# A change to a kernel

A Trainium2 kernel in raw Bass. Each change is traced through the code before it is run; then its result is given, and at the end why.

## The inputs

From the reference program:

~~~python
kernel_name = 'mk_decoder_postln_d1_seqx_r4_87b41d'
~~~

The reference program's inputs, by name, type and shape:

~~~text
x: float32 [32, 128, 256]
ctx_1024: float32 [32, 128, 256]
L0_attn_qkv_weights: float32 [256, 768]
L0_xattn_Wq: float32 [256, 256]
L0_xattn_Wk: float32 [256, 256]
L0_xattn_Wv: float32 [256, 256]
L0_ffn_gate_w: float32 [256, 8]
L0_ffn_gate_b: float32 [8]
L0_ffn_sw1: float32 [1, 256, 512]
L0_ffn_sb1: float32 [1, 512]
L0_ffn_sw2: float32 [1, 256, 256]
L0_ffn_sb2: float32 [1, 256]
L0_ffn_rw1: float32 [8, 256, 512]
L0_ffn_rb1: float32 [8, 512]
L0_ffn_rw2: float32 [8, 256, 256]
L0_ffn_rb2: float32 [8, 256]
~~~

## The kernel

This version passes the check below. Parts that the changes do not touch are left out, as marked.

~~~python
from contextlib import ExitStack
import numpy as np
import concourse.bass as bass
from concourse import mybir
F32 = mybir.dt.float32
BF16 = mybir.dt.bfloat16
U32 = mybir.dt.uint32
I32 = mybir.dt.int32
ALU = mybir.AluOpType
ACT = mybir.ActivationFunctionType
AX_X = mybir.AxisListType.X
P = 128
B, S, D = 32, 128, 256
DC = D // P
H, DH = 16, 16
NU = S // DH
GB = P // DH
NG = B // GB
NE, TOPK, FFN = 8, 2, 256
VW = 32
CG = P // VW
BANK = 512
REGION = B * S + P
TILES = B * S * TOPK // P + NE - 1
IDLE_ROW = NE * REGION
IDLE = TILES - B * S * TOPK // P
XROWS = IDLE_ROW + IDLE * P
PACKET = D + 5
SLOTS = 12
GROUPS = [(lo, 4) for lo in range(0, B - 4, 4)] + [(B - 4, 2), (B - 2, 2)]
MAX_ORDER = (1, 0, 3, 2)
ROWS = B * S
QB = 4
NQ = B // QB
EARLY = 4
EPS = 1e-5
NEG_INF = -1000000000.0
GAMMA, THETA, SCALE_BASE = 0.96875, 10000.0, 512.0
assert S == P and GB * DH == P and H * DH == D
def shape_tables():
    i = np.arange(P)
    ident = np.eye(P, dtype=np.float32)
    causal = np.where(i[None, :] <= i[:, None], 0.0, NEG_INF).astype(np.float32)
    diff = (i[None, :] - i[:, None]).astype(np.float64)
# ... lines 45 to 55 left out
    f32 = np.concatenate([ident, decay, rot_cos, rot_sin,
                          np.tile(np.arange(NE), (P, 1)), np.tile(np.arange(NE) * REGION, (P, 1)),
                          i[:, None], np.tile((np.arange(NE)[None, :] <= np.arange(NE)[:, None]).reshape(-1), (P, 1)),
                          np.tile(np.arange(TILES), (P, 1)), np.tile(np.arange(TILES) * P, (P, 1)),
                          np.arange(B)[None, :] * S + i[:, None],
                          ROWS + i[:, None], 0 * i[:, None], 0 * i[:, None] - 1], 1)
    before = (i[:, None] < i[None, :]).astype(np.float32)
    bf = np.concatenate([ident, before, np.ones((P, P)), causal], 1)
    return np.ascontiguousarray(f32, np.float32), np.ascontiguousarray(bf, np.float32)
def group_of(t):
    return min(t // 4, len(GROUPS) - 2) + (t >= B - 2)
def group_step(q):
    return GROUPS[q][0] + GROUPS[q][1] + 4
def groups_at(n, lag):
    return [q for q in range(len(GROUPS)) if group_step(q) + lag == n]
def sent_at(n):
    return [lo + j for q, (lo, size) in enumerate(GROUPS) for j in range(size)
            if group_step(q) + 4 + (j if size == 4 else 0) == n]
def decoder_kernel(nc, x, ctx_turned, wqkv, xwq, xwk, xwv, gate_w, gate_b, sw1, sb1, sw2, sb2,
                   rw1, rb1, rw2, rb2, table_f32, table_bf16, x_turned, x_blocks, out):
    ctx = ExitStack()
    with ctx:
        def sb(name, shape, dt=F32):
            return ctx.enter_context(nc.sbuf_tensor(name, shape, dt))
        def sem(name):
            return ctx.enter_context(nc.semaphore(name))
        k_dram = nc.dram_tensor("k_dram", (B, DH, GB, 2 * DH * NU), F32).ap()
        totals = [nc.dram_tensor(f"total{r}", (ROWS + P, D), F32).ap() for r in range(2)]
        x2T_dram = nc.dram_tensor("x2T_dram", (B, P, DC, P), F32).ap()
        sent = nc.dram_tensor("sent", (XROWS, PACKET), F32).ap()
        ps = ctx.enter_context(nc.psum_tensor("ps", [P, 8, BANK], F32))
        SCORE = [ps[:, u, :] for u in range(4)]
        PROBT = ps[:, 4, :]
        HEADS_T = ps[:, 5, :].rearrange("p (x t) -> p x t", t=P)
        HEADS = ps[:, 5, :].rearrange("p (h v) -> p h v", v=VW)
        QV = ps[:, 6, :]
        Q_TURNED = ps[:, 6, 0:D].rearrange("p (r t) -> p r t", t=P)
        SCX = ps[:, 7, 0:P]
        YX = ps[:, 6, 0:D]
        K_TURNED = ps[:, 7, 0:D].rearrange("p (r t) -> p r t", t=P)
        XV = ps[:, 7, D:2 * D]
        TR = ps[:, 7, 0:D]
        GATE = ps[:, 7, D:D + NE]
        PREFIX = ps[:, 7, D + NE:D + 5 * NE].rearrange("p (b e) -> p b e", e=NE)
        TOTAL = ps[:, 7, D + 5 * NE:D + 6 * NE]
        tf = sb("tf", [P, 10 * P + 2 * NE + 1 + NE * NE + 2 * TILES + B + 3])
        ident = tf[:, 0:P]
# ... lines 103 to 122 left out
        BH, BY = NE * 2 * FFN, NE * D
        attn_only = sb("attn_only", [P, BH + BY])
        taken = [0]
        def take(*dims):
            lo, names = taken[0], "abcd"[:len(dims)]
            taken[0] += int(np.prod(dims))
            assert taken[0] <= BH + BY
            return attn_only[:, lo:taken[0]].rearrange(f"p ({' '.join(names)}) -> p {' '.join(names)}",
                                                       **dict(zip(names, dims)))
        wqkv_sb = take(DC, 3 * D)
        xT = take(2, DC, P)
        kp = take(2, 2, 2 * DH, NU)
        qT = take(2, DC, P)
        FREE_EARLY = taken[0] // (2 * FFN)
# ... lines 137 to 148 left out
        sb2_sb = sb("sb2_sb", [P, D])
        first_use = sb("first_use", [P, 6 * GB * D])
        def part(n, *dims):
            names = "abcd"[:len(dims)]
            return first_use[:, n * GB * D:(n + 1) * GB * D].rearrange(
                f"p ({' '.join(names)}) -> p {' '.join(names)}", **dict(zip(names, dims)))
        RW1 = NE * DC * 2 * FFN
        rw1_sb = first_use[:, 0:RW1]
        rw2_sb = first_use[:, RW1:RW1 + NE * FFN // P * D]
        assert RW1 + NE * FFN // P * D <= 6 * GB * D
        pT = sb("pT", [P, 4, 4, P])
        va = sb("va", [P, 3, H, VW])
        oT = sb("oT", [P, H // CG, P])
        att = sb("att", [P, 2, D])
        res1 = sb("res1", [P, 2, D])
        xv = sb("xv", [P, 2, D])
        x1T = sb("x1T", [P, 2, DC, P])
        rot = sb("rot", [P, 2, 4, P])
        x1 = sb("x1", [P, 2, D])
        res2 = sb("res2", [P, 2, D])
        kept = sb("kept", [P, EARLY * QB, D])
        nmax = sb("nmax", [P, 2, H])
        prob = sb("prob", [P, 2, H, P])
        rden = sb("rden", [P, 2, H])
        xTu = ([prob[:, r, :, :].rearrange("p h t -> p (h t)").rearrange("p (u c b i) -> p u c b i", c=DC, u=NU, b=GB)
                for r in range(2)]
               + [part(NG + r, NU, DC, GB * DH).rearrange("p u c (b i) -> p u c b i", b=GB) for r in range(2)])
        bn1 = sb("bn1", [P, 2, 6])
        mv1 = sb("mv1", [P, 2, 2])
# ... lines 178 to 226 left out
        x2T4 = prob[:, :, :, :].rearrange("p r h t -> p (r h t)").rearrange("p (q b c t) -> p q b c t", q=EARLY, b=QB, c=DC)
        ssil = pT[:, :, :, :].rearrange("p u n t -> p (u n t)").rearrange("p (q f t) -> p q f t", q=2, f=FFN // P)
        sgh = tile_parts[:, :].rearrange("p (q f t) -> p q f t", q=2, f=FFN // P)
        fin = first_use[:, 0:B * D].rearrange("p (b d) -> p b d", d=D)
        def odd_of(q):
            lo = q % 4 * QB * D
            return (first_use[:, B * D + lo:B * D + lo + QB * D] if q < 4 else attn_only[:, lo:lo + QB * D]
                    ).rearrange("p (b d) -> p b d", d=D)
        bn3 = sb("bn3", [P, NQ, QB, 6])
# ... lines 236 to 256 left out
        v_set = sem("v_set")
# ... lines 258 to 261 left out
        expd = sem("expd")
        p_turned = sem("p_turned")
        pT_set = sem("pT_set")
        oT_set = sem("oT_set")
        heads_turned = sem("heads_turned")
        heads_made = sem("heads_made")
        den_set = sem("den_set")
# ... lines 269 to 354 left out
        PLAN_STEPS = 15
        TAILS_POOL, TAILS_SP = NE // 4, NE // 4 + 3 * NE // 8
        out_stored = sem("out_stored")
        block = ctx.enter_context(nc.Block())
        FIRST_STEP, END_STEP = -2, group_step(len(GROUPS) - 1) + 5
        def live(t):
            return 0 <= t < B
        def expd_count(t, u):
            return 4 * t + MAX_ORDER.index(u) + 1
        def after(eng, what, count):
            if not isinstance(count, int) or count > 0:
                eng.wait_ge(what, count)
        def kk_of(g):
            return first_use[:, g * GB * D:(g + 1) * GB * D]
        @block.sync
        def _(eng):
# ... lines 371 to 381 left out
            def load_small():
                eng.dma_start(gate_w_sb[:, :, :], gate_w.rearrange("(c p) n -> p c n", p=P)).then_inc(small_in, 16)
                eng.dma_start(gate_b_sb[:, 0:NE], gate_b.rearrange("(o n) -> o n", o=1).broadcast_to([P, NE])).then_inc(small_in, 16)
                eng.dma_start(sb1_sb[:, :], sb1[0].rearrange("(c p) -> p c", p=P), allow_slow_non_contiguous=True).then_inc(small_in, 16)
                eng.dma_start(sb2_sb[:, :], sb2.broadcast_to([P, D])).then_inc(small_in, 16)
                eng.dma_start(tf[:, P:], table_f32[:, P:]).then_inc(tables_in, 16)
                eng.dma_start(tb[:, :], table_bf16).then_inc(tables_in, 16)
                for w, src in ((xwq_sb, xwq), (xwk_sb, xwk), (xwv_sb, xwv)):
                    eng.dma_start(w[:, :, :], src.rearrange("(c p) n -> p c n", p=P)).then_inc(xw_in, 16)
            def store_k(g):
                eng.wait_ge(kk_set, g * 4 + 4)
                eng.dma_start(k_dram[g * GB:(g + 1) * GB].rearrange("b i g f -> (b i) (g f)"),
                              kk_of(g)).then_inc(k_stored[min(g, 1)], 16)
            load_small()
            store_k(0)
            def load_rb_h(first, end):
                for e in range(first, end):
                    eng.dma_start(rb_h[:, e * 2 * FFN:(e + 1) * 2 * FFN], rb1[e:e + 1, :].broadcast_to([P, 2 * FFN])
                                  ).then_inc(rb_in, 16)
            def load_turned(q):
                eng.dma_start(x2T4[:, q % EARLY, :, :, :], x2T_dram[q * QB:(q + 1) * QB].rearrange("b p c t -> p b c t")
                              ).then_inc(x2T4_in[q % EARLY], 16)
            def step(n):
# ... lines 405 to 423 left out
                if 2 < n <= 2 + NE // 2:
# ... lines 425 to 427 left out
                    for e in range(2 * (n - 3), 2 * (n - 2)):
                        lo = e * DC * 2 * FFN
                        eng.dma_start(rw1_sb[:, lo:lo + DC * 2 * FFN].rearrange("p (c n) -> p c n", c=DC),
                                      rw1[e].rearrange("(c p) n -> p c n", p=P)).then_inc(ffn_in, 16)
                        lo = e * FFN // P * D
                        eng.dma_start(rw2_sb[:, lo:lo + FFN // P * D].rearrange("p (c n) -> p c n", c=FFN // P),
                                      rw2[e].rearrange("(c p) n -> p c n", p=P)).then_inc(ffn_in, 16)
                t = n - 2
# ... lines 436 to 479 left out
            def store_kept(q):
                eng.wait_ge(sy_added, 2 * q + 2)
                eng.dma_start(totals[0][q * QB * S:(q + 1) * QB * S, :].rearrange("(b p) d -> p b d", p=P),
                              kept[:, q * QB:(q + 1) * QB, :]).then_inc(kept_stored, 16)
# ... lines 484 to 506 left out
            for q in range(NQ):
                eng.wait_ge(y3_set, (q + 1) * QB)
                eng.dma_start(out[q * QB:(q + 1) * QB].rearrange("b p d -> p b d"), fin[:, q * QB:(q + 1) * QB, :]
                              ).then_inc(out_stored, 16)
            eng.wait_ge(out_stored, 16 * NQ)
        @block.gpsimd
        def _(eng):
            eng.memset(neg_half[:, :], -0.5)
            eng.memset(zeros[:, :], 0.0)
            eng.memset(gate_b_sb[:, NE:3 * NE], 0.0)
            eng.memset(va[:, :, :, :], 0.0).then_inc(consts_set, 1)
            eng.wait_ge(consts_set, 1)
            eng.memset(va[:, :, :, DH:DH + 1], 1.0)
            eng.memset(kp[:, :, :, :, :], 0.0).then_inc(consts_set, 1)
            eng.wait_ge(consts_set, 2)
            def turn_into(t, m, made, done):
                eng.wait_ge(made, 2 * t + 2)
                after(eng, scx_made, t - 1)
                for e in range(2):
                    eng.tensor_tensor(rot[:, t % 2, m + e, :], ra[:, t % 2, m + e, :], rb[:, t % 2, m + 1 - e, :],
                                      ALU.add).then_inc(done, 1)
            def step(n):
                if n == 2:
                    eng.wait_ge(zeros_set, 1)
                    eng.dma_start(sent[IDLE_ROW:XROWS, :].rearrange("(n p) d -> p n d", p=P),
                                  zeros[:, :].unsqueeze(1).broadcast_to([P, IDLE, PACKET])).then_inc(idle_sent, 16)
                    eng.dma_start(totals[0][ROWS:ROWS + P, :], zeros[:, 0:D]).then_inc(idle_sent, 16)
                if n == 8:
                    eng.dma_start(totals[1][:, :].rearrange("(n p) d -> p n d", p=P),
                                  zeros[:, 0:D].unsqueeze(1).broadcast_to([P, B + 1, D])).then_inc(idle_sent, 16)
                t = n - 5
                if live(t):
                    eng.wait_ge(x2_set, t + 1)
                    if t == 0:
                        eng.wait_ge(small_in, 64)
                    after(eng, x2_stored[t % 2], (t - EARLY * QB) // 2 * 16)
                    eng.tensor_tensor(kept[:, t, :] if t < EARLY * QB else x2b[:, t % 2, :], packets[:, t % SLOTS, 0:D],
                                      sb2_sb[:, :], ALU.add).then_inc(x2b_set, 1)
                for t in sent_at(n):
                    eng.wait_ge(pos_set, group_of(t) + 1)
                    eng.wait_ge(scored, 4 * min(n + 1, B))
                    for j in range(TOPK):
                        eng.indirect_dma_start(sent, bass.IndirectOffsetOnAxis(ap=pos[:, t, j:j + 1], axis=0),
                                               packets[:, t % SLOTS, :], None).then_inc(sent_in[t % SLOTS], 16)
                t = n - 3
                if live(t):
                    turn_into(t, 0, pk_set, rot_k_set)
                    turn_into(t, 2, pq_set, rot_q_set)
                t = n - 2
                if live(t):
                    eng.wait_ge(mv1_set, 2 * t + 2)
                    eng.tensor_tensor(rstd1[:, t % 2, :], mv1[:, t % 2, 1:2], neg_half[:, 0:1], ALU.pow).then_inc(rstd1_set, 1)
                t = n - 4
                if live(t):
                    eng.wait_ge(mv2_set, 2 * t + 2)
                    eng.tensor_tensor(rstd2[:, t % 2, :], mv2[:, t % 2, 1:2], neg_half[:, 0:1], ALU.pow).then_inc(rstd2_set, 1)
# ... lines 563 to 568 left out
            def product(i, r):
                eng.wait_ge(sil_set, i + 1)
                after(eng, gh_turned, i - 1)
                eng.tensor_tensor(gate_h[:, r, :], hid[:, r, FFN:2 * FFN], sil[:, r, :], ALU.mult).then_inc(gh_set, 1)
            def tile_weight(i, slot):
                eng.wait_ge(part_set, i + 1)
                eng.tensor_tensor(weight[:, slot:slot + 1], weight_part[:, slot:slot + 1], xg[:, slot, D + 3:D + 4],
                                  ALU.add).then_inc(weight_set, 1)
            def wait_rows(i, r, added):
                eng.wait_ge(yw_set, i + 1)
                eng.wait_ge(packet_row, i + 1)
                after(eng, row_added[r], 16 * added)
            def add_rows(slot):
                eng.indirect_dma_start(totals[slot % 2], bass.IndirectOffsetOnAxis(ap=result_row[:, slot:slot + 1], axis=0),
                                       yw[:, slot % 4, :], None, compute_op=ALU.add).then_inc(row_added[slot % 2], 16)
# ... lines 584 to 594 left out
            def tiles(k, ns=range(8)):
                for n in ns:
                    product(8 * k + n, n % 2)
                    wait_rows(8 * k + n - 3, (n + 1) % 2, 4 * k + (n - 3) // 2)
                    tile_weight(8 * k + n, n % 4)
                    add_rows((n - 3) % 8)
# ... lines 601 to 607 left out
            def root(q):
                eng.wait_ge(mv3_set, (q + 1) * (QB + 1))
                eng.tensor_tensor(rstd3[:, q, :], var3[:, q, :], neg_half[:, :], ALU.pow).then_inc(rstd3_set, 1)
            def join(q):
                eng.wait_ge(fin_in[q], 32)
                rows = fin[:, q * QB:(q + 1) * QB, :]
                eng.tensor_tensor(rows, rows, odd_of(q), ALU.add).then_inc(joined, 1)
# ... lines 615 to 631 left out
        def _(eng):
            def project_k(g, j, bank):
                for i in range(2):
                    for c in range(DC):
                        mm = eng.matmul(ps[:, bank, i * D:(i + 1) * D].rearrange("p (g c d) -> p g c d", c=2, d=DH),
                                        xTu[g][:, 2 * j + i, c, :, :].rearrange("p b i -> p (b i)"),
                                        wqkv_sb[:, c, D:2 * D].rearrange("p (c g d) -> p g c d", c=2, d=DH),
                                        start=(c == 0), stop=(c == DC - 1))
                mm.then_inc(k_made, 1)
# ... lines 641 to 656 left out
            def project(t):
                eng.wait_ge(xT_in[t % 2], t // 2 * 16 + 16)
                if t < 4:
                    after(eng, q_set, t)
                    after(eng, v_set, t)
                if t == 4:
                    eng.wait_ge(pq_set, 2)
                after(eng, res2_set, t - 4)
                for m in range(DC):
                    for c in range(DC):
                        eng.matmul(QV[:, m * P:(m + 1) * P], wqkv_sb[:, c, m * P:(m + 1) * P], xT[:, t % 2, c, :],
                                   start=(c == 0), stop=(c == DC - 1))
                for c in range(DC):
                    mm = eng.matmul(QV[:, D:2 * D], xT[:, t % 2, c, :], wqkv_sb[:, c, 2 * D:3 * D],
                                    start=(c == 0), stop=(c == DC - 1))
                mm.then_inc(qv_made, 1)
            def lay_first_masks():
                for u in range(4):
                    eng.matmul(SCORE[u].rearrange("p (h j) -> p h j", j=P), ident_bf, causal_bf, start=True, stop=False,
                               skip_group_check=True)
            def scores(t):
                eng.wait_ge(q_set, t + 1)
# ... lines 679 to 681 left out
                for c in range(2):
                    for e in range(2):
                        n = 2 * c + e
                        for u in range(4):
                            mm = eng.matmul(SCORE[u][:, n * P:(n + 1) * P].rearrange("p (d u) -> p d u", u=NU),
                                            qT[32 * u:32 * u + 32, t % 2, c, :],
                                            kp[32 * u:32 * u + 32, t % 2, e, c * DH:(c + 1) * DH, :],
                                            start=False, stop=(n == 3), skip_group_check=True)
                            if n == 3:
                                mm.then_inc(scored, 1)
            def turn_probs(t, u):
                eng.wait_ge(expd, expd_count(t, u))
                after(eng, pT_set, t * 4 + u)
                for n in range(4):
                    mm = eng.transpose(PROBT[:, n * P:(n + 1) * P], prob[:, t % 2, 4 * u + n, :], ident)
                mm.then_inc(p_turned, 1)
            def weigh(t):
                eng.wait_ge(pT_set, t * 4 + 4)
                eng.wait_ge(v_set, t + 1)
                after(eng, att_set, t)
                for h in range(H):
                    lo = h % CG * VW
                    mm = eng.matmul(HEADS_T[lo:lo + VW, h // CG, :], va[:, t % 3, h, :],
                                    pT[:, h % 8 // 2, 2 * (h // 8) + h % 2, :], start=True, stop=True)
                mm.then_inc(heads_made, 1)
            def shared_half(q, f, half, bank):
                if f == 0 and half == 0:
                    eng.wait_ge(x2T4_in[q % EARLY], q // EARLY * 16 + 16)
                cols = half * FFN + f * P
                for c in range(DC):
                    mm = eng.matmul(ps[:, bank + half, :].rearrange("p (b t) -> p b t", b=QB),
                                    sw1_sb[:, c, cols:cols + P], x2T4[:, q % EARLY, :, c, :],
                                    start=(c == 0), stop=(c == DC - 1))
                if half == 1:
                    mm.then_inc(shid_made, 1)
            def shared_hidden(q, f, bank):
                if q > 0:
                    eng.wait_ge(sgh_set, 2 * (q - 1) + f + 1)
                for half in range(2):
                    shared_half(q, f, half, bank)
            def shared_output(q, bank):
                eng.wait_ge(sgh_set, 2 * q + 2)
                for i in range(2):
                    if 0 < q < EARLY:
                        eng.wait_ge(sy_added, 2 * (q - 1) + i + 1)
                    for b in (2 * i, 2 * i + 1):
                        for c in range(FFN // P):
                            mm = eng.matmul(ps[:, bank + i, b % 2 * D:(b % 2 + 1) * D], sgh[:, q % 2, c, b * P:(b + 1) * P],
                                            sw2_sb[:, c, :], start=(c == 0), stop=(c == FFN // P - 1))
                    mm.then_inc(sy_made, 1)
            def shared_between(n):
                if n == B + 1:
                    eng.wait_ge(ffn_in, 16 * (2 + 2 * NE))
                    eng.wait_ge(expd, 4 * B)
                    shared_hidden(0, 0, 0)
                if n == B + 2:
# ... lines 738 to 750 left out
            def bank7_read(n):
                eng.wait_ge(gc_set, min(n - 5, B))
                for q in groups_at(n - 1, 3):
                    eng.wait_ge(base_set, q + 2)
            def step(n):
# ... lines 756 to 775 left out
                    for q in groups_at(n - 1, 3):
                        eng.wait_ge(base_set, q + 2)
                    for m in range(2):
                        for c in range(DC):
                            eng.matmul(K_TURNED[:, m, :], xwk_sb[:, c, m * P:(m + 1) * P], cT[:, t % 2, c, :],
                                       start=(c == 0), stop=(c == DC - 1))
                    for c in range(DC):
                        mm = eng.matmul(XV, cT[:, t % 2, c, :], xwv_sb[:, c, :], start=(c == 0), stop=(c == DC - 1))
                    mm.then_inc(xkv_made, 1)
                t = n - 2
                if live(t):
                    eng.wait_ge(oT_set, t + 1)
                    for b in range(H // CG):
                        mm = eng.transpose(ps[:, 5, b * P:(b + 1) * P], oT[:, b, :], ident)
                    mm.then_inc(heads_turned, 1)
                if live(n - 1):
                    turn_probs(n - 1, 1)
                t = n - 3
                if live(t):
                    if n < B:
                        eng.wait_ge(q_set, n + 1)
                        eng.wait_ge(v_set, n + 1)
                    else:
                        eng.wait_ge(res2_set, n - 4)
                    for m in range(2):
# ... lines 801 to 829 left out
                if live(t):
# ... lines 831 to 834 left out
                    else:
                        eng.wait_ge(res2_set, t)
                    eng.matmul(YX, scx[:, t % 2, :], xv[:, t % 2, :], start=True, stop=True).then_inc(yx_made, 1)
                if live(n - 1):
                    turn_probs(n - 1, 3)
# ... lines 840 to 851 left out
                for q in groups_at(n, 3):
# ... lines 853 to 856 left out
                    eng.matmul(ps[:, 7, D + NE:D + (1 + size) * NE], before_bf,
                               picks[:, q % 2, 0:size, :].rearrange("p b e -> p (b e)"), start=True, stop=False,
                               skip_group_check=True)
                    for j in range(size - 1):
                        eng.matmul(ps[:, 7, D + (2 + j) * NE:D + (1 + size) * NE], ones_bf,
                                   picks[:, q % 2, 0:size - 1 - j, :].rearrange("p b e -> p (b e)"), start=False,
                                   stop=(j == size - 2), skip_group_check=True)
                    for j in range(size):
                        mm = eng.matmul(TOTAL, ones_bf, picks[:, q % 2, j, :], start=(j == 0), stop=(j == size - 1))
# ... lines 866 to 887 left out
            XGT = ps[:, 2, 0:D]
            GHT = ps[:, 3, 0:FFN]
            def turn_x(i, slot, loads):
                eng.wait_ge(xg_in[slot], loads * 16)
                after(eng, xgT_set, i)
                for c in range(DC):
                    mm = eng.transpose(XGT[:, c * P:(c + 1) * P], xg[:, slot, c * P:(c + 1) * P], ident)
                mm.then_inc(xg_turned, 1)
            def turn_h(i, r):
                eng.wait_ge(gh_set, i + 1)
                after(eng, ghT_set, i)
                for c in range(FFN // P):
                    mm = eng.transpose(GHT[:, c * P:(c + 1) * P], gate_h[:, r, c * P:(c + 1) * P], ident)
                mm.then_inc(gh_turned, 1)
            def hidden(i, r, e):
                eng.wait_ge(xgT_set, i + 1)
                after(eng, hid_set, i - 1)
                for c in range(DC):
                    mm = eng.matmul(ps[:, r, :], xgT[:, r, c, :],
                                    rw1_sb[:, bass.ds(e * (DC * 2 * FFN) + c * 2 * FFN, 2 * FFN)],
                                    start=(c == 0), stop=(c == DC - 1))
                mm.then_inc(hid_made, 1)
            def result(i, r, e):
                eng.wait_ge(ghT_set, i + 1)
                after(eng, yg_set, i - 1)
                for c in range(FFN // P):
                    mm = eng.matmul(ps[:, 4 + r, 0:D], ghT[:, r, c, :],
                                    rw2_sb[:, bass.ds(e * (FFN // P * D) + c * D, D)],
                                    start=(c == 0), stop=(c == FFN // P - 1))
                mm.then_inc(yg_made, 1)
            def expert(i):
                return eng.value_load(tile_expert[0:1, bass.ds(i, 1)], min_val=0, max_val=NE - 1)
# ... lines 920 to 961 left out
            eng.wait_ge(sy_added, 2 * EARLY + 2)
            shared_output(EARLY + 2, 2)
            shared_hidden(EARLY + 3, 1, 0)
            eng.wait_ge(sy_added, 2 * EARLY + 4)
            shared_output(EARLY + 3, 4)
        @block.scalar
        def _(eng):
            def exps(t, u):
                eng.wait_ge(maxed, expd_count(t, u))
                after(eng, p_turned, (t - 2) * 4 + u + 1)
                for n in range(4):
                    ins = eng.activation(prob[:, t % 2, 4 * u + n, :], SCORE[u][:, n * P:(n + 1) * P], ACT.Exp,
                                         bias=nmax[:, t % 2, 4 * u + n:4 * u + n + 1])
                ins.then_inc(expd, 1)
            def out_probs(t, u):
                eng.wait_ge(p_turned, t * 4 + u + 1)
                after(eng, heads_made, t)
                eng.copy(pT[:, u, :, :].rearrange("p n t -> p (n t)"), PROBT).then_inc(pT_set, 1)
            def lay_mask(t, u):
                eng.wait_ge(expd, expd_count(t - 1, u))
                eng.copy(SCORE[u].rearrange("p (h j) -> p h j", j=P), causal_bf).then_inc(far_laid, 1)
            def shared_silu(q, f, bank):
                eng.wait_ge(shid_made, 2 * q + f + 1)
                after(eng, sgh_set, 2 * (q - 2) + f + 1)
                eng.activation(ssil[:, q % 2, f, :], ps[:, bank, :], ACT.Silu, bias=sb1_sb[:, f:f + 1]).then_inc(ssil_set, 1)
            def shared_between(n):
                if n == B + 1:
                    eng.wait_ge(heads_made, B)
                    shared_silu(0, 0, 0)
                if n == B + 2:
                    shared_silu(0, 1, 2)
                if n == B + 3:
                    shared_silu(1, 0, 0)
                if n == B + 5:
                    shared_silu(1, 1, 2)
                if n == B + 6:
                    shared_silu(2, 0, 0)
            def step(n):
                if live(n - 1):
                    out_probs(n - 1, 0)
                t = n - 2
                if live(t):
                    eng.wait_ge(heads_made, t + 1)
                    after(eng, heads_turned, t)
                    eng.copy(oT[:, :, :].rearrange("p x t -> p (x t)"), ps[:, 5, :]).then_inc(oT_set, 1)
                if live(n):
                    exps(n, 1)
                for q in groups_at(n, 1):
                    size = GROUPS[q][1]
                    eng.wait_ge(gs_set, q + 1)
                    eng.activation(gexp[:, q % 2, 0:size, :], gs[:, q % 2, 0:size, :], ACT.Exp).then_inc(gexp_set, 1)
                t = n - 3
                if live(t):
                    eng.wait_ge(xkv_made, t + 1)
                    after(eng, yx_made, t - 1)
                    eng.copy(xv[:, t % 2, :], XV).then_inc(xv_set, 1)
                if live(n):
                    exps(n, 0)
                if live(n - 1):
                    out_probs(n - 1, 1)
                if live(n) and live(n + 1):
                    lay_mask(n + 1, 1)
                if live(n - 1):
                    out_probs(n - 1, 2)
                shared_between(n)
                t = n - 5
                if live(t):
                    eng.wait_ge(x2_turned, t + 1)
                    after(eng, x2T_stored[t % 2], t // 2 * 16)
                    after(eng, gate_made, t - 1)
                    eng.copy(x2T[:, t % 2, :, :].rearrange("p c t -> p (c t)"), TR).then_inc(x2T_set, 1)
                if live(n):
                    exps(n, 3)
                if live(n - 1):
                    out_probs(n - 1, 3)
                if live(n):
                    exps(n, 2)
                t = n - 2
                if live(t):
                    eng.wait_ge(x1_turned, t + 1)
                    after(eng, xq_made, t - 1)
                    eng.copy(x1T[:, t % 2, :, :].rearrange("p c t -> p (c t)"), TR).then_inc(x1T_set, 1)
                if live(n) and live(n + 1):
                    lay_mask(n + 1, 2)
                t = n + 1
                if live(t):
                    eng.wait_ge(qv_made, t + 1)
                    after(eng, scored, (t - 1) * 4)
                    eng.mul(qT[:, t % 2, :, :].rearrange("p c t -> p (c t)"), QV[:, 0:D], 1.0 / np.sqrt(DH)).then_inc(q_set, 1)
                    after(eng, heads_made, t - 2)
                    if t < 3:
                        eng.wait_ge(consts_set, 2)
                    eng.copy(va[:, t % 3, :, 0:DH], QV[:, D:2 * D].rearrange("p (h d) -> p h d", d=DH)).then_inc(v_set, 1)
            for n in range(FIRST_STEP, END_STEP):
                step(n)
            eng.wait_ge(plan_step, 1)
            for e in range(TAILS_SP, NE):
                end = eng.value_load(tail_rows[0:1, e:e + 1], min_val=0, max_val=IDLE_ROW - P)
                eng.dma_start(sent[bass.ds(end, P), :], zeros[:, :]).then_inc(zeros_laid, 16)
            shared_silu(2, 1, 2)
            shared_silu(3, 0, 0)
            shared_silu(3, 1, 2)
            def first_row(i):
                return eng.value_load(tile_row[0:1, bass.ds(i, 1)], min_val=0, max_val=XROWS - P)
            def load(i, slot):
                after(eng, xg_turned, i - 3)
                after(eng, packet_row, i - 3)
                after(eng, weight_set, i - 3)
                eng.dma_start(xg[:, slot, :], sent[bass.ds(first_row(i), P), :]).then_inc(xg_in[slot], 16)
            def silu(i, r):
                eng.wait_ge(hid_set, i + 1)
                after(eng, gh_set, i - 1)
                eng.activation(sil[:, r, :], hid[:, r, 0:FFN], ACT.Silu).then_inc(sil_set, 1)
            def out_x(i, r):
                eng.wait_ge(xg_turned, i + 1)
                after(eng, hid_made, i - 1)
                eng.copy(xgT[:, r, :, :].rearrange("p c t -> p (c t)"), ps[:, 2, 0:D]).then_inc(xgT_set, 1)
            def out_h(i, r):
                eng.wait_ge(gh_turned, i + 1)
                after(eng, yg_made, i - 1)
                eng.copy(ghT[:, r, :, :].rearrange("p c t -> p (c t)"), ps[:, 3, 0:FFN]).then_inc(ghT_set, 1)
            def weighted(i, r, slot, added):
                eng.wait_ge(yg_set, i + 1)
                eng.wait_ge(weight_set, i + 1)
                after(eng, row_added[r], 16 * (added - 1))
                eng.activation(yw[:, slot, :], yg[:, r, :], ACT.Copy, scale=weight[:, slot:slot + 1]).then_inc(yw_set, 1)
# ... lines 1088 to 1110 left out
            def finish(q):
                eng.wait_ge(shift3_set, q + 1)
                for b in range(QB):
                    t = q * QB + b
                    eng.activation(fin[:, t, :], fin[:, t, :], ACT.Identity, bias=shift3[:, q, b:b + 1],
                                   scale=rstd3[:, q, b:b + 1]).then_inc(y3_set, 1)
            shared_silu(4, 0, 6)
# ... lines 1118 to 1131 left out
        def _(eng):
            def out_k(g, j, bank):
                eng.wait_ge(k_made, g * 4 + j + 1)
                eng.tensor_copy(kk_of(g).rearrange("p (a u) -> p u a", u=NU)[:, 2 * j:2 * j + 2, :],
                                ps[:, bank, :].rearrange("p (u a) -> p u a", u=2)).then_inc(kk_set, 1)
# ... lines 1137 to 1143 left out
            def maxes(t, u):
                eng.wait_ge(scored, t * 4 + u + 1)
                after(eng, expd, expd_count(t - 2, u))
                eng.tensor_reduce(nmax[:, t % 2, 4 * u:4 * u + 4], SCORE[u].rearrange("p (h j) -> p h j", j=P),
                                  AX_X, ALU.max, negate=True).then_inc(maxed, 1)
            def turned(t, m, source, made, done, free):
                eng.wait_ge(made, t + 1)
                if made is xkv_made:
                    eng.wait_ge(xv_set, t + 1)
                after(eng, free, 2 * (t - 1))
                for into, table in ((ra, rot_cos), (rb, rot_sin)):
                    eng.tensor_tensor(into[:, t % 2, m:m + 2, :], source, table[:, m:m + 2, :], ALU.mult).then_inc(done, 1)
            def aggregate(t, bn, mv, bn_set, mv_set):
                eng.wait_ge(bn_set, t + 1)
                eng.bn_aggr(mv[:, t % 2, :], bn[:, t % 2, :]).then_inc(mv_set, 1)
            def add_eps(t, mv, mv_set):
                eng.wait_ge(mv_set, 2 * t + 1)
                eng.tensor_scalar(mv[:, t % 2, 1:2], mv[:, t % 2, 1:2], EPS, None, ALU.add).then_inc(mv_set, 1)
            def largest_logit(q):
                size = GROUPS[q][1]
                eng.wait_ge(gc_set, GROUPS[q][0] + size)
                eng.tensor_reduce(lmax[:, q % 2, 0:size], gc[:, q % 2, 0:size, :], AX_X, ALU.max).then_inc(lmax_set, 1)
            def lower_logits(q):
                size = GROUPS[q][1]
                eng.wait_ge(lmax_set, q + 1)
                eng.tensor_tensor(gs[:, q % 2, 0:size, :], gc[:, q % 2, 0:size, :],
                                  lmax[:, q % 2, 0:size].unsqueeze(2).broadcast_to([P, size, NE]), ALU.subtract).then_inc(gs_set, 1)
            def sum_gates(q):
                size = GROUPS[q][1]
                eng.wait_ge(gexp_set, q + 1)
                eng.tensor_reduce(gsum[:, q % 2, 0:size], gexp[:, q % 2, 0:size, :], AX_X, ALU.add).then_inc(gsum_set, 1)
            def invert_gates(q):
                size = GROUPS[q][1]
                eng.wait_ge(gsum_set, q + 1)
                eng.reciprocal(ginv[:, q % 2, 0:size], gsum[:, q % 2, 0:size]).then_inc(ginv_set, 1)
            def gate_probs(q):
                size = GROUPS[q][1]
                eng.wait_ge(ginv_set, q + 1)
                eng.tensor_tensor(gprob[:, q % 2, 0:size, :], gexp[:, q % 2, 0:size, :],
                                  ginv[:, q % 2, 0:size].unsqueeze(2).broadcast_to([P, size, NE]), ALU.mult).then_inc(gprob_set, 1)
            def top_probs(q):
                lo, size = GROUPS[q]
                eng.wait_ge(gprob_set, q + 1)
                for j in range(size):
                    eng.max(top_p[:, lo + j, :], gprob[:, q % 2, j, :]).then_inc(top_p_set, 1)
            def top_experts(q):
                lo, size = GROUPS[q]
                for j in range(size):
                    eng.wait_ge(top_p_set, lo + j + 1)
                    eng.max_index(top_i[:, q % 2, j, :], top_p[:, lo + j, :], gprob[:, q % 2, j, :]).then_inc(top_i_set, 1)
            def end_packets(q):
                lo, size = GROUPS[q]
                slot = lo % SLOTS
                eng.wait_ge(top_i_set, lo + size)
                eng.tensor_copy(packets[:, slot:slot + size, D + 1:D + 3], top_i[:, q % 2, 0:size, 0:TOPK]).then_inc(top_f_set, 1)
                eng.tensor_copy(packets[:, slot:slot + size, D + 3], top_p[:, lo:lo + size, 0])
                eng.tensor_tensor(packets[:, slot:slot + size, D + 4], top_p[:, lo:lo + size, 1], top_p[:, lo:lo + size, 0],
                                  ALU.subtract)
                eng.tensor_copy(packets[:, slot:slot + size, D], result_rows[:, lo:lo + size])
            def pick_experts(q):
                lo, size = GROUPS[q]
                slot = lo % SLOTS
                eng.wait_ge(top_f_set, q + 1)
                eng.tensor_tensor(pick[:, q % 2, 0:size, :, :],
                                  expert_ids.unsqueeze(1).unsqueeze(1).broadcast_to([P, size, TOPK, NE]),
                                  packets[:, slot:slot + size, D + 1:D + 3].unsqueeze(3).broadcast_to([P, size, TOPK, NE]),
                                  ALU.is_equal).then_inc(pick_set, 1)
            def count_picks(q):
                size = GROUPS[q][1]
                eng.wait_ge(pick_set, q + 1)
                eng.tensor_tensor(picks[:, q % 2, 0:size, :], pick[:, q % 2, 0:size, 0, :], pick[:, q % 2, 0:size, 1, :],
                                  ALU.add).then_inc(picks_set, 1)
            def places(q):
                size = GROUPS[q][1]
                eng.wait_ge(prefix_made, q + 1)
                eng.wait_ge(base_set, q + 1)
                eng.wait_ge(x1T_set, min(group_step(q) + 2, B))
                eng.tensor_tensor(place[:, q % 2, 0:size, :], PREFIX[:, 0:size, :],
                                  base[:, :].unsqueeze(1).broadcast_to([P, size, NE]), ALU.add).then_inc(place_set, 1)
                eng.wait_ge(place_set, q + 1)
                eng.tensor_tensor(base[:, :], base[:, :], TOTAL, ALU.add).then_inc(base_set, 1)
            def my_places(q):
                size = GROUPS[q][1]
                eng.tensor_tensor(mine[:, q % 2, 0:size, :, :], pick[:, q % 2, 0:size, :, :],
                                  place[:, q % 2, 0:size, :].unsqueeze(2).broadcast_to([P, size, TOPK, NE]),
                                  ALU.mult).then_inc(mine_set, 1)
            def positions(q):
                lo, size = GROUPS[q]
                eng.wait_ge(mine_set, q + 1)
                with nc.allow_low_precision(reason="a whole number below 2**24, summed in float32: exact"):
                    eng.tensor_reduce(pos[:, lo:lo + size, :], mine[:, q % 2, 0:size, :, :], AX_X, ALU.add).then_inc(pos_set, 1)
            def lay_mask(t, u):
                eng.wait_ge(expd, expd_count(t - 1, u))
                eng.tensor_copy(SCORE[u].rearrange("p (h j) -> p h j", j=P), causal_bf).then_inc(near_laid, 1)
            def shared_gate(q, f, bank):
                eng.wait_ge(ssil_set, 2 * q + f + 1)
                after(eng, sy_made, 2 * (q - 2) + 2)
                eng.scalar_tensor_tensor(out=sgh[:, q % 2, f, :], in0=ps[:, bank + 1, :], scalar=sb1_sb[:, 2 + f:3 + f],
                                         in1=ssil[:, q % 2, f, :], op0=ALU.add, op1=ALU.mult).then_inc(sgh_set, 1)
            def add_shared(q, bank):
                if q < EARLY:
                    eng.wait_ge(x2b_set, (q + 1) * QB)
                else:
                    eng.wait_ge(joined, q + 1)
                for i in range(2):
                    rows = (kept if q < EARLY else fin)[:, q * QB + 2 * i:q * QB + 2 * i + 2, :].rearrange("p b d -> p (b d)")
                    eng.wait_ge(sy_made, 2 * q + i + 1)
                    eng.tensor_tensor(rows, ps[:, bank + i, :], rows, ALU.add).then_inc(sy_added, 1)
# ... lines 1252 to 1266 left out
            def step(n):
                t2, t3, t4, t5 = n - 2, n - 3, n - 4, n - 5
                r2, r4 = t2 % 2, t4 % 2
                if live(n):
                    for u in MAX_ORDER[:3]:
                        maxes(n, u)
                    if n < 2:
                        maxes(n, MAX_ORDER[3])
                if n == 0:
                    for j, bank in enumerate((4, 5, 7)):
                        out_k(NG - 1, j, bank)
                if n == 1:
                    out_k(NG - 1, 3, 5)
                if live(t2):
                    eng.wait_ge(heads_turned, t2 + 1)
                    eng.reciprocal(rden[:, r2, :], HEADS[:, :, DH]).then_inc(den_set, 1)
                if live(t3):
                    turned(t3, 0, K_TURNED, xkv_made, pk_set, rot_k_set)
                if live(t2):
                    eng.wait_ge(den_set, t2 + 1)
                    eng.tensor_tensor(att[:, r2, :].rearrange("p (h d) -> p h d", d=DH), HEADS[:, :, 0:DH],
                                      rden[:, r2, :].unsqueeze(2).broadcast_to([P, H, DH]), ALU.mult).then_inc(att_set, 1)
                if live(t3):
                    turned(t3, 2, Q_TURNED, xq_made, pq_set, rot_q_set)
                if live(t4):
                    eng.wait_ge(scx_made, t4 + 1)
                    eng.tensor_tensor(scx[:, r4, :], SCX, decay, ALU.mult).then_inc(scx_set, 1)
                if live(t2):
                    eng.wait_ge(att_set, t2 + 1)
                    eng.wait_ge(xn_in[r2], t2 // 2 * 16 + 16)
                    eng.tensor_tensor(res1[:, r2, :], att[:, r2, :], xn[:, r2, :], ALU.add).then_inc(res1_set, 1)
                    eng.wait_ge(res1_set, t2 + 1)
                    eng.bn_stats(bn1[:, r2, :], res1[:, r2, :]).then_inc(bn1_set, 1)
                if live(t4):
                    eng.wait_ge(yx_made, t4 + 1)
                    eng.tensor_tensor(res2[:, r4, :], YX, x1[:, r4, :], ALU.add).then_inc(res2_set, 1)
                if live(t2):
                    aggregate(t2, bn1, mv1, bn1_set, mv1_set)
                    add_eps(t2, mv1, mv1_set)
                if live(n) and n >= 2:
                    maxes(n, MAX_ORDER[3])
                if live(t4):
                    eng.wait_ge(res2_set, t4 + 1)
                    eng.bn_stats(bn2[:, r4, :], res2[:, r4, :]).then_inc(bn2_set, 1)
                if live(t2):
                    eng.wait_ge(rstd1_set, t2 + 1)
                    after(eng, res2_set, t2 - 1)
                    eng.tensor_scalar(x1[:, r2, :], res1[:, r2, :], mv1[:, r2, 0:1], rstd1[:, r2, :],
                                      ALU.subtract, ALU.mult).then_inc(x1_set, 1)
                if live(t5):
# ... lines 1317 to 1343 left out
            def planned(ins):
                steps[0] += 1
                ins.then_inc(plan_step, 1)
                eng.wait_ge(plan_step, steps[0])
# ... lines 1348 to 1373 left out
            def biased(i, r, e):
                eng.wait_ge(hid_made, i + 1)
                after(eng, gh_set, i - 1)
                eng.tensor_tensor(hid[:, r, :], ps[:, r, :], rb_h[:, bass.ds(e * (2 * FFN), 2 * FFN)], ALU.add).then_inc(hid_set, 1)
            def weight_parts(i, slot, loads):
                eng.wait_ge(xg_in[slot], loads * 16)
                eng.scalar_tensor_tensor(out=weight_part[:, slot:slot + 1], in0=tile_e[:, bass.ds(i, 1)],
                                         scalar=xg[:, slot, D + 2:D + 3], in1=xg[:, slot, D + 4:D + 5],
                                         op0=ALU.is_equal, op1=ALU.mult).then_inc(part_set, 1)
            def rows_of(i, slot, added):
                after(eng, row_added[slot % 2], 16 * added)
                eng.tensor_copy(result_row[:, slot:slot + 1], xg[:, slot % 4, D:D + 1]).then_inc(packet_row, 1)
            def out_y(i, r, e):
                eng.wait_ge(yg_made, i + 1)
                after(eng, yw_set, i - 1)
                eng.tensor_tensor(yg[:, r, :], ps[:, 4 + r, 0:D], rb_y[:, bass.ds(e * D, D)], ALU.add).then_inc(yg_set, 1)
            def expert(i):
                return eng.value_load(tile_expert[0:1, bass.ds(i, 1)], min_val=0, max_val=NE - 1)
# ... lines 1392 to 1412 left out
            def moments(q):
                if q < EARLY:
                    eng.wait_ge(joined, q + 1)
                for b in range(QB):
                    if q >= EARLY:
                        eng.wait_ge(sy_added, 2 * q + b // 2 + 1)
                    eng.bn_stats(bn3[:, q, b, :], fin[:, q * QB + b, :]).then_inc(bn3_set, 1)
                eng.wait_ge(bn3_set, (q + 1) * QB)
                for b in range(QB):
                    eng.bn_aggr(mv3[:, q, b, :], bn3[:, q, b, :]).then_inc(mv3_set, 1)
                eng.wait_ge(mv3_set, (q + 1) * QB + q)
                eng.tensor_scalar(var3[:, q, :], mv3[:, q, :, 1], EPS, None, ALU.add).then_inc(mv3_set, 1)
            def shifts(q):
                eng.wait_ge(rstd3_set, q + 1)
                eng.scalar_tensor_tensor(out=shift3[:, q, :], in0=mv3[:, q, :, 0], scalar=-1.0, in1=rstd3[:, q, :],
                                         op0=ALU.mult, op1=ALU.mult).then_inc(shift3_set, 1)
# ... lines 1429 to 1457 left out
_INS = ['x', 'ctx_1024', 'L0_attn_qkv_weights', 'L0_xattn_Wq', 'L0_xattn_Wk', 'L0_xattn_Wv', 'L0_ffn_gate_w',
        'L0_ffn_gate_b', 'L0_ffn_sw1', 'L0_ffn_sb1', 'L0_ffn_sw2', 'L0_ffn_sb2', 'L0_ffn_rw1', 'L0_ffn_rb1',
        'L0_ffn_rw2', 'L0_ffn_rb2']
def kernel(**inputs):
# ... lines 1462 to 1476 left out
    args = [nc.dram_tensor(f"in_{name}", a.shape, mybir.dt.from_np(a.dtype), kind="ExternalInput").ap()
            for name, a in arrays.items()]
    out = nc.dram_tensor("out_0", (B, S, D), F32, kind="ExternalOutput").ap()
# ... lines 1480 to 1483 left out
~~~

## The check

Each version is built for the chip and then run in the instruction-level simulator with its race detector on. The run must end, and the outputs must be finite and agree with the reference within bounds. A version can fail by a data race, a semaphore race, a deadlock, NaN or inf, wrong values, a read of memory that it has not written, or a refusal by the build. The simulator fills memory that was never written with NaN and refuses most reads of bytes that still belong to an earlier tile. The race detector takes semaphore waits and drains, with what follows from them, as order. Queue order serves between TensorE's matmuls and transposes, except in the row-tile case below; on another engine it does not order a compute instruction's write after an earlier compute instruction's read, whatever the distance. It also counts as data races, when nothing orders them, two engines on one PSUM bank and 32-partition quadrant, reads included; two matmuls from different row tiles of one tiling mode into one bank and quadrant; and two Pool instructions in which different Q7 cores both read or both write the same 16 partitions, the cores being counted from each operand's start partition. A wait on an engine's compute instruction covers its earlier compute instructions. Most reads of SBUF or PSUM bytes last written under another tensor's name are refused, padding included.

## Change 1, to the kernel above

~~~diff
--- before.py
+++ after.py
@@ -29,6 +29,7 @@
 SLOTS = 12
 GROUPS = [(lo, 4) for lo in range(0, B - 4, 4)] + [(B - 4, 2), (B - 2, 2)]
 MAX_ORDER = (1, 0, 3, 2)
+HEAD_OF = [[2 * u + n % 2 + 8 * (n // 2) for n in range(4)] for u in range(4)]
 ROWS = B * S
 QB = 4
 NQ = B // QB
@@ -86,8 +87,8 @@
         ps = ctx.enter_context(nc.psum_tensor("ps", [P, 8, BANK], F32))
         SCORE = [ps[:, u, :] for u in range(4)]
         PROBT = ps[:, 4, :]
-        HEADS_T = ps[:, 5, :].rearrange("p (x t) -> p x t", t=P)
-        HEADS = ps[:, 5, :].rearrange("p (h v) -> p h v", v=VW)
+        HEADS_T = ps[:, 5, 0:D].rearrange("p (x t) -> p x t", t=P)
+        HEADS = ps[:, 5, 0:D].rearrange("p (h d) -> p h d", d=DH)
         QV = ps[:, 6, :]
         Q_TURNED = ps[:, 6, 0:D].rearrange("p (r t) -> p r t", t=P)
         SCX = ps[:, 7, 0:P]
@@ -158,7 +159,8 @@
         assert RW1 + NE * FFN // P * D <= 6 * GB * D
         pT = sb("pT", [P, 4, 4, P])
         va = sb("va", [P, 3, H, VW])
-        oT = sb("oT", [P, H // CG, P])
+        oT = sb("oT", [P, D // P, P])
+        den = sb("den", [P, 2, H])
         att = sb("att", [P, 2, D])
         res1 = sb("res1", [P, 2, D])
         xv = sb("xv", [P, 2, D])
@@ -516,7 +518,6 @@
             eng.memset(gate_b_sb[:, NE:3 * NE], 0.0)
             eng.memset(va[:, :, :, :], 0.0).then_inc(consts_set, 1)
             eng.wait_ge(consts_set, 1)
-            eng.memset(va[:, :, :, DH:DH + 1], 1.0)
             eng.memset(kp[:, :, :, :, :], 0.0).then_inc(consts_set, 1)
             eng.wait_ge(consts_set, 2)
             def turn_into(t, m, made, done):
@@ -699,10 +700,13 @@
                 eng.wait_ge(pT_set, t * 4 + 4)
                 eng.wait_ge(v_set, t + 1)
                 after(eng, att_set, t)
-                for h in range(H):
-                    lo = h % CG * VW
-                    mm = eng.matmul(HEADS_T[lo:lo + VW, h // CG, :], va[:, t % 3, h, :],
-                                    pT[:, h % 8 // 2, 2 * (h // 8) + h % 2, :], start=True, stop=True)
+                for x in range(D // P):
+                    for e in range(2):
+                        for g in range(CG):
+                            h = 2 * CG * x + 2 * g + e
+                            mm = eng.matmul(HEADS_T[g * VW:(g + 1) * VW, x, :], va[:, t % 3, h, :],
+                                            pT[:, h % 8 // 2, 2 * (h // 8) + h % 2, :], start=(e == 0), stop=(e == 1),
+                                            skip_group_check=True)
                 mm.then_inc(heads_made, 1)
             def shared_half(q, f, half, bank):
                 if f == 0 and half == 0:
@@ -785,7 +789,7 @@
                 t = n - 2
                 if live(t):
                     eng.wait_ge(oT_set, t + 1)
-                    for b in range(H // CG):
+                    for b in range(D // P):
                         mm = eng.transpose(ps[:, 5, b * P:(b + 1) * P], oT[:, b, :], ident)
                     mm.then_inc(heads_turned, 1)
                 if live(n - 1):
@@ -971,7 +975,8 @@
                 after(eng, p_turned, (t - 2) * 4 + u + 1)
                 for n in range(4):
                     ins = eng.activation(prob[:, t % 2, 4 * u + n, :], SCORE[u][:, n * P:(n + 1) * P], ACT.Exp,
-                                         bias=nmax[:, t % 2, 4 * u + n:4 * u + n + 1])
+                                         bias=nmax[:, t % 2, 4 * u + n:4 * u + n + 1],
+                                         accum_out=den[:, t % 2, HEAD_OF[u][n]:HEAD_OF[u][n] + 1])
                 ins.then_inc(expd, 1)
             def out_probs(t, u):
                 eng.wait_ge(p_turned, t * 4 + u + 1)
@@ -1003,7 +1008,7 @@
                 if live(t):
                     eng.wait_ge(heads_made, t + 1)
                     after(eng, heads_turned, t)
-                    eng.copy(oT[:, :, :].rearrange("p x t -> p (x t)"), ps[:, 5, :]).then_inc(oT_set, 1)
+                    eng.copy(oT[:, :, :].rearrange("p x t -> p (x t)"), ps[:, 5, 0:D]).then_inc(oT_set, 1)
                 if live(n):
                     exps(n, 1)
                 for q in groups_at(n, 1):
@@ -1051,7 +1056,8 @@
                     after(eng, heads_made, t - 2)
                     if t < 3:
                         eng.wait_ge(consts_set, 2)
-                    eng.copy(va[:, t % 3, :, 0:DH], QV[:, D:2 * D].rearrange("p (h d) -> p h d", d=DH)).then_inc(v_set, 1)
+                    eng.copy(va[:, t % 3, :, :].rearrange("p (j e) (f d) -> p j (e f) d", e=2, d=DH)[:, :, 0:4:3, :],
+                             QV[:, D:2 * D].rearrange("p (j e d) -> p j e d", e=2, d=DH)).then_inc(v_set, 1)
             for n in range(FIRST_STEP, END_STEP):
                 step(n)
             eng.wait_ge(plan_step, 1)
@@ -1277,14 +1283,15 @@
                         out_k(NG - 1, j, bank)
                 if n == 1:
                     out_k(NG - 1, 3, 5)
-                if live(t2):
-                    eng.wait_ge(heads_turned, t2 + 1)
-                    eng.reciprocal(rden[:, r2, :], HEADS[:, :, DH]).then_inc(den_set, 1)
+                if live(n - 1):
+                    eng.wait_ge(expd, 4 * n)
+                    eng.reciprocal(rden[:, (n - 1) % 2, :], den[:, (n - 1) % 2, :]).then_inc(den_set, 1)
                 if live(t3):
                     turned(t3, 0, K_TURNED, xkv_made, pk_set, rot_k_set)
                 if live(t2):
+                    eng.wait_ge(heads_turned, t2 + 1)
                     eng.wait_ge(den_set, t2 + 1)
-                    eng.tensor_tensor(att[:, r2, :].rearrange("p (h d) -> p h d", d=DH), HEADS[:, :, 0:DH],
+                    eng.tensor_tensor(att[:, r2, :].rearrange("p (h d) -> p h d", d=DH), HEADS,
                                       rden[:, r2, :].unsqueeze(2).broadcast_to([P, H, DH]), ALU.mult).then_inc(att_set, 1)
                 if live(t3):
                     turned(t3, 2, Q_TURNED, xq_made, pq_set, rot_q_set)
~~~

### Trace

1. The hunks, in order.
 - `HEAD_OF[u][n] = 2u + n%2 + 8(n//2)` is added.
 - `HEADS_T` and `HEADS` shrink to columns 0:256 of bank 5, and `HEADS` becomes 16 heads by 16.
 - `oT` becomes [P, 2, P] and `den` [P, 2, 16] is new.
 - Pool: the ones memset into `va` goes.
 - PE `weigh`: pairs of heads accumulate into one 32-partition strip. The head transposes drop from 4 to 2.
 - ACT: `exps` gains `accum_out` into `den`, the `oT` copy reads 256 columns, and the V copy uses a stepped destination.
 - DVE: the reciprocal moves to tile n-1 behind `expd`, and the `heads_turned` wait moves to before `att`.

2. V layout. `va[:, t%3]` viewed as `(j e) (f d) -> j (e f) d` has index 2e+f with stride 16. The slice `0:4:3` takes 0 and 3, that is e=0 with f=0 and e=1 with f=1. Even heads fill columns 0:16 and odd heads 16:32. The shape is [P, 8, 2, 16] and the source `(j e d)` is the same. The steps are 64, 48 and 1 elements along one partition, and the merge of e (32) over f (16) is regular.

3. Are the other halves of `va` written? `eng.memset(va[:, :, :, :], 0.0)` covers all of them under that name. The V copy never touches them. For t<3, ACT waits `consts_set` 2, which is raised by a Pool instruction after the `va` memset. The retained `wait_ge(consts_set, 1)` also stands before the kp memset. Closed by that wait. The WAR on slot t%3 is still guarded by `heads_made` t-2, which covers `weigh(t-3)`.

4. `weigh` indices. With x=0, g=0, e=0/1, h is 0 and 1. With x=0, g=3, h is 6 and 7. With x=1, g=3, e=1, h is 15. Each strip receives rows 32g+16e+d, and column block x holds features 128x onward, so the flat feature is 16h+d. After the two transposes, `HEADS` as `(h d)` reads exactly head h.

5. Does a `start` erase an open partial sum? The order for x=0 is e=0 over g=0..3 (start), then e=1 over g=0..3. The Trainium skill's PSUM page says `first_mm` clears the bank only on the quadrants written, and groups in different quadrants are independent. Strip g is quadrant g, so g=1's start leaves g=0's bits. For x=1 the start clears bits of x=0's columns, but those sums are complete and the data stays. All matmuls contract 128 partitions, so no differing row tiles occur. The zero half of `va` adds 0 to the partner's rows. The sums are right.

6. Bank 5 ordering. The ACT copy waits `heads_made` t+1, and also `heads_turned` t for `oT` reuse. The transposes wait `oT_set` t+1. `att` waits `heads_turned` t2+1 in its new place. `weigh(t)` waits `att_set` t, so the last DVE reader of tile t-1 is finished. The old second reader, the reciprocal of `HEADS[:, :, DH]`, is gone. Columns 256:512 are neither copied nor transposed now, so none are read unwritten.

7. `den` contents. `SCORE[u]` has queries on partitions and keys along the free axis, so the sum of each exp row is the softmax denominator. Block n is c=n//2, e=n%2. `pT` is addressed by u=h%8//2, n=2(h//8)+h%2, whose inverse is `HEAD_OF`: u=0 gives 0,1,8,9 and u=3 gives 6,7,14,15. All 16 columns are written once per tile. Masked entries give exp of about -1e9, which is 0. The accumulator output is a [P,1] fp32 SBUF operand, which the ScalarE pages allow. The printed text does not show the builder's reset of the accumulator between instructions, so that remains builder behaviour.

8. RAW on `den`. At step n the DVE waits `expd` ≥ 4n. That is all four increments of tile n-1, each on the last of four activations, and it covers the earlier three. Step 1 waits 4, step 16 waits 64 and step 32 waits 128.

9. WAR on `den`. Tile t's exps write slot t%2, last read by the reciprocal of t-2 at DVE step t-1. `exps(t,u)` waits `maxed` ≥ `expd_count(t,u)`, raised by `maxes(t,u)` at DVE step t, later on the same engine. A wait on it covers the reciprocal. For t=2, `exps(2,1)` needs `maxed` 9, issued after the step 1 reciprocal of tile 0. The WAW is covered as well, since that reciprocal waited for `expd`.

10. WAR on `rden`. Step n writes slot (n-1)%2, and `att` of tile n-3 read that slot at step n-1. DVE queue order would not serve here. Step n-1 has `eng.wait_ge(att_set, t2 + 1)` with t2=n-3 before `res1`, so the read is complete. For step 3: write slot 0, `att(0)` was waited at step 2. At step 33 no reciprocal runs, and `att(31)` reads slot 1 from step 32. Closed.

11. `den_set`. The reciprocal of t raises it to t+1 at step t+1, and `att(t)` at step t+2 waits t+1. One engine increments it in order, and rden's RAW is ordered. There is no competing increment.

12. Can the DVE block for ever at `expd` 4n? `exps(n-1,2)` needs `maxed` from step n-1. In a middle step, n=16, DVE issues it at the end of step 15. ACT's preceding waits at step 15 are `out_probs(14,*)`, `xkv_made` 13 and `x2_turned` for tile 10, whose printed DVE sources are steps up to 15. `maxes(16,3)` already waits `scored` 68, and scores overwrite banks masked only after `expd` of tile 15. At n=1 all four maxes of tile 0 lie in step 0. At n=32 the same ACT chain uses steps up to 31. No cycle appears; PE lines in `step` are partly left out.

13. Does moving the `heads_turned` wait expose `turned(t3, 0, ...)`? It waits `xkv_made`, `xv_set` and `rot_k_set` itself. On PE the head transposes (bank 5) directly follow the `xkv_made` increment, so the old wait covered no bank 7 work beyond it. The matching ACT read of bank 7, `XV`, is finished by `xv_set`. Closed.

14. Space: `den` adds 128 bytes and `oT` gives back 1024 bytes per partition. Lines that might use `oT` under another view are left out, and nothing is claimed of them.

15. Weighing: no fault was found. The riskiest new access is `accum_out` into `den[:, t % 2, ...]` against the early reciprocal. It is closed by `eng.wait_ge(expd, 4 * n)` one way and `eng.wait_ge(maxed, expd_count(t, u))` the other. The forecast is that the version passes, with residual risk in accumulator handling and unseen lines.

Verdict before the run: it passes the check (chance of passing: 88 in 100).

### Result

The version passed the check. It also gave the right result on a Trainium2 chip.

## Why change 1 passed

A near version failed with a data race:

~~~text
RaceCondition: Single-core race (core 0)
WRITE(rden) without proper synchronization with prior op WRITE(rden) which is DVE instruction #34, but this WRITE is only synchronized with DVE instructions through #31.
Prior Instruction I-9261 : DVE Reciprocal wait:S[heads_turned]>=1 out=[dt.float32@rden_set:[[32, 128], [1, 16]]] in=[dt.float32@ps_set+2576:[[4096, 128], [32, 16]]]  update:S[den_set]++1
Current Instruction I-6582 : ACT Activation wait:S[p_turned]>=2 out=[dt.float32@prob_set+512:[[4096, 128], [1, 128]], dt.float32@rden_set+4:[[32, 128], [1, 1]]] in=[dt.float32@ps_set+512:[[4096, 128], [1, 128]], dt.float32@nmax_set+4:[[32, 128], [1, 1]], 1, 0] func=ActivationFunctionType.Exp 
~~~

From that version to this one (the hunks that bear on the fault; 7 others are left out):

~~~diff
--- before.py
+++ after.py
@@ -159,5 +160,6 @@
         pT = sb("pT", [P, 4, 4, P])
         va = sb("va", [P, 3, H, VW])
-        oT = sb("oT", [P, H // CG, P])
+        oT = sb("oT", [P, D // P, P])
+        den = sb("den", [P, 2, H])
         att = sb("att", [P, 2, D])
         res1 = sb("res1", [P, 2, D])
@@ -972,5 +976,6 @@
                 for n in range(4):
                     ins = eng.activation(prob[:, t % 2, 4 * u + n, :], SCORE[u][:, n * P:(n + 1) * P], ACT.Exp,
-                                         bias=nmax[:, t % 2, 4 * u + n:4 * u + n + 1], accum_out=rden[:, t % 2, 4 * u + n:4 * u + n + 1])
+                                         bias=nmax[:, t % 2, 4 * u + n:4 * u + n + 1],
+                                         accum_out=den[:, t % 2, HEAD_OF[u][n]:HEAD_OF[u][n] + 1])
                 ins.then_inc(expd, 1)
             def out_probs(t, u):
@@ -1278,12 +1284,13 @@
                 if n == 1:
                     out_k(NG - 1, 3, 5)
-                if live(t2):
-                    eng.wait_ge(heads_turned, t2 + 1)
-                    eng.reciprocal(rden[:, r2, :], HEADS[:, :, DH]).then_inc(den_set, 1)
+                if live(n - 1):
+                    eng.wait_ge(expd, 4 * n)
+                    eng.reciprocal(rden[:, (n - 1) % 2, :], den[:, (n - 1) % 2, :]).then_inc(den_set, 1)
                 if live(t3):
                     turned(t3, 0, K_TURNED, xkv_made, pk_set, rot_k_set)
                 if live(t2):
+                    eng.wait_ge(heads_turned, t2 + 1)
                     eng.wait_ge(den_set, t2 + 1)
-                    eng.tensor_tensor(att[:, r2, :].rearrange("p (h d) -> p h d", d=DH), HEADS[:, :, 0:DH],
+                    eng.tensor_tensor(att[:, r2, :].rearrange("p (h d) -> p h d", d=DH), HEADS,
                                       rden[:, r2, :].unsqueeze(2).broadcast_to([P, H, DH]), ALU.mult).then_inc(att_set, 1)
                 if live(t3):
~~~

The riskiest point is the reuse of the denominator slot. In the near version ACT's `accum_out=rden[...]` and the DVE reciprocal both wrote `rden`. The message's ACT instruction (`p_turned` >= 2, `rden_set+4`, `prob_set+512`) fits `exps(2,1)`. Its `maxed` wait is 9, raised by `maxes(2,1)`, the first DVE instruction of step 2. Two more maxes follow, then tile 0's `eng.reciprocal(rden[:, r2, :], HEADS[:, :, DH])`. This agrees with the message: synchronized through #31, reciprocal #34. Nothing kept ACT's write behind the DVE write.

The passing version gives the sums their own buffer `den` and moves tile 0's reciprocal to step 1, behind `eng.wait_ge(expd, 4 * n)`. That reciprocal now precedes `maxes(2,1)` on DVE, so `exps(2,1)`, waiting for `maxed` 9, also waits for its read of `den`. The check's rule decides: "A wait on an engine's compute instruction covers its earlier compute instructions."

ACT no longer writes `rden`. Its reuse by DVE is held by `eng.wait_ge(att_set, t2 + 1)` in the step before. Values stay right because `HEAD_OF` matches the `pT` indexing, and each `start=(e == 0)` falls in its own quadrant for the open pair; the PSUM page says groups in different quadrants are independent.

The trace in hindsight. The forecast was right. Step 9 decided it: `exps(2,1)` needs `maxed` 9, issued after the step 1 reciprocal. Steps 8 and 10 closed the read of `den` and the reuse of `rden`.

Step 12 has two slips. "DVE issues it at the end of step 15" is false: `maxes(n, MAX_ORDER[3])` is followed by the `bn2` statistics and the `x1` write. "ACT's preceding waits at step 15 are" gives an incomplete list: `heads_made` 14, `heads_turned` 13 and `yx_made` 11 stand there too. Neither changes the outcome.

Step 12 also rested on partly omitted PE and DVE `step` lines, and step 7 left accumulator reset to the builder. The simulator pass and the separate chip result settle both doubts for this program.

To carry over. When an accumulator output takes over a value that another engine post-processes, check that the wait guarding slot reuse is met by that engine's last access to the slot or by a compute instruction that it issued after it, and whether both engines write the same buffer.
